# A change to a kernel

A Trainium2 kernel in raw Bass. Each change is traced through the code before it is run; then its result is given, and at the end why.

## The inputs

From the reference program:

~~~python
kernel_name = 'mk_cond_seq_d1_seqx_r2_8b4419'
_drawn_inputs = setup_inputs
def setup_inputs(seed: int=0):
    np.random.seed(seed)
    _w = jnp.asarray
    def _rec_inputs():
        import jax
        import jax.numpy as jnp
        _rk = jax.random.key(seed)
        x = -0.0003929 + 0.9999 * jax.random.normal(jax.random.fold_in(_rk, 1), (4, 1024, 512), jnp.float32)
        _lenS = 1024 - jax.random.randint(jax.random.fold_in(_rk, 7), (4,), 0, max(1, 1024 // 4) + 1, jnp.int32)
        _lenS2 = 1024 - jax.random.randint(jax.random.fold_in(_rk, 8), (4,), 0, max(1, 1024 // 4) + 1, jnp.int32)
        cond_256 = -0.0209273 + 1.04763 * jax.random.normal(jax.random.fold_in(_rk, 11), (4, 128), jnp.float32)
        return (x, cond_256)
    x, cond_256 = _rec_inputs()
    def _L0_cond_setup():
        import jax, jax.numpy as jnp
        import numpy as np
        EPS = 1e-06
        def act_quant(x):
            scale = 127.0 / jnp.clip(jnp.max(jnp.abs(x), axis=-1, keepdims=True), 1e-05, None)
            return jnp.clip(jnp.round(x * scale), -128.0, 127.0) / scale
        def weight_quant(w):
            scale = 1.0 / jnp.clip(jnp.mean(jnp.abs(w)), 1e-05, None)
            return jnp.clip(jnp.round(w * scale), -1.0, 1.0) / scale
        key = jax.random.key(seed)
        k0, k1, k2, k3, k4 = jax.random.split(key, 5)
        B, S, D, FF, C = (4, 2048, 512, 2048, 128)
        return {'x': jax.random.normal(k0, (B, S, D), jnp.float32), 'cond': jax.random.normal(k1, (B, C), jnp.float32), 'norm_w': jax.random.normal(k2, (D, C), jnp.float32) * 0.02, 'up_w': jax.random.normal(k3, (2 * FF, D), jnp.float32) * 0.02, 'down_w': jax.random.normal(k4, (D, FF), jnp.float32) * 0.02}
    _L0_cond_all = _L0_cond_setup()
    _L0_cond_in = {k: v for k, v in _L0_cond_all.items() if k in ('norm_w', 'up_w', 'down_w')}
    del _L0_cond_all
    return {'x': x, 'cond_256': cond_256, 'L0_cond_norm_w': _L0_cond_in['norm_w'], 'L0_cond_up_w': _L0_cond_in['up_w'], 'L0_cond_down_w': _L0_cond_in['down_w']}
def setup_inputs(seed=0):
    import zlib
    import numpy as np
    out = dict(_drawn_inputs(seed))
    spreads = {}
    factors = {}
    for name, (base, spread) in spreads.items():
        noise = np.random.default_rng([zlib.crc32(name.encode()), seed]).standard_normal(out[name].shape)
        drawn = base * np.exp(spread * noise) if base else spread * noise
        out[name] = jnp.asarray(drawn.astype(out[name].dtype))
    for name, factor in factors.items():
        out[name] = (out[name] * factor).astype(out[name].dtype)
    return out
~~~

## The kernel

This version passes the check below. Parts that the changes do not touch are left out, as marked.

~~~python
import math
from contextlib import ExitStack
import concourse.bass as bass
from concourse import mybir
P = 128
Q = 32
ALU = mybir.AluOpType
ACT = mybir.ActivationFunctionType
F32 = mybir.dt.float32
I32 = mybir.dt.int32
FP16 = mybir.dt.float16
BF16 = mybir.dt.bfloat16
FP8 = mybir.dt.float8e4
# ... lines 14 to 26 left out
NOP = 7
def bass_cond_norm_geglu_bitlinear(
    nc: bass.Bass,
    x_rows: bass.AP,
# ... lines 31 to 36 left out
):
    T, D = x_rows.shape
    NB, _, cols = x_cols.shape
    C, B = cond_t.shape
    J = up_t.shape[0]
    KT = D // P
    TB = T // NB
    HB = TB // 2
    TT = TB // P
# ... lines 46 to 48 left out
    WS = 4 * 2 * P
    WL = WA + WS
    PAD = 2 * P
    XO = NOP * 2 * HB
    PER_B = NB // B
    DC = WJ // D
    ND = J // DC
    NJ = NB * J
    LS = 4
    RS = 4
    NV = 3
    NG = 2
    assert C == P and TB == 512 and D == 512 and cols == KT * TB and J == 16 and WJ == DC * D and NB == 8
    x_rows = x_rows.rearrange("(b p i) d -> b p (i d)", p=P, i=TT)
# ... lines 63 to 78 left out
    def made_at(c, k):
        return made_before(c) + made(c).index(k) + 1
    Q_ORDER = [*range(2, J), 0, 1]
    Q_AT = {j: k for k, j in enumerate(Q_ORDER)}
    Q_FIRST = 3
    Q_COUNT = (2,) * 8
    D_AT = 10
    LOAD_DOWN_AT = (10, 10, 11, 11, 11, 12, 12, 14, 15, 16, 17, 17, 18, 18, 18, 19)
    LOW_DOWN_AT = (12, 13, 14, 15, 15, 16, 16, 16, 17, 17, 18, 18, 18, 19, 19, 20)
    NR = 7
    RS_DRAM = 4
# ... lines 90 to 95 stand in the diff
        def sem(name):
            return ctx.enter_context(nc.semaphore(name))
        rs_dram = nc.dram_tensor("rs_dram", [NB, P * TT], F32, kind="Internal").ap()
        lo_dram = nc.dram_tensor("w_lo_dram", [J, P, WL], FP16, kind="Internal").ap()
        w_hi = sb("w_hi", [P, PAD + J * WO], FP16)
        w_lo = sb("w_lo", [P, LS * WL], FP16)
        w_unscale = sb("w_unscale", [P, J], F32)
        h_unscale = sb("h_unscale", [P, J], F32)
        dw_room = sb("dw", [P, J * D], BF16)
        dw = dw_room[:, 0:J * D // 2].bitcast(FP8)
        sums = sb("sums", [P, 2 * WS], F32)
        xt = sb("xt", [P, KT, TB], F32)
        xs = sb("xs", [P, 2, D], F32)
        res = sb("res", [P, 2, D], F32)
        ta = sb("ta", [P, 2, HB], F32)
        tb = sb("tb", [P, 2, HB], F32)
        x_hi = sb("x_hi", [P, 2 * XO], FP16)
        x_lo = sb("x_lo", [P, 2 * XO], FP16)
# ... lines 114 to 117 left out
        q = sb("q", [P, J * TB], FP16)
        raw = [q[:, k * 4 * TB:(k + 1) * 4 * TB].bitcast(F32) for k in range(RS)]
        down_sum_raw = [dw_room[:, k * 2 * WJ:(k + 1) * 2 * WJ].bitcast(F32) for k in range(4)]
        down_raw = [res[:, 0, :], res[:, 1, :], *[sums[:, k * D:(k + 1) * D] for k in range(4)],
                    p5[:].rearrange("p a n -> p (a n)")]
        xs_first = h[:, 8 * TB:12 * TB]
        xs_second = h[:, 12 * TB:16 * TB]
        xs_third = h[:, 16 * TB:18 * TB]
        q_last = w_hi[:, 0:J * TB]
        norm_sb = ta[:].rearrange("p a n -> p (a n)")
        res_late = [ta[:].rearrange("p a n -> p (a n)"), tb[:].rearrange("p a n -> p (a n)"),
                    *[xt[:, k, :] for k in range(KT)]]
        turned = ta[:].rearrange("p a n -> p (a n)")
# ... lines 131 to 136 stand in the diff
        cs_unscale = sb("cs_unscale", [P, 1], F32)
        peak = sb("peak", [P, 3], F32)
        peak_all = sb("peak_all", [P, 3], F32)
        p2 = sb("p2", [P, 3], F32)
        cs_scale = sb("cs_scale", [P, 1], F32)
        w_scale = sb("w_scale", [P, J], F32)
        sumsq = sb("sumsq", [P, TT], F32)
        ms = sb("ms", [P, TT], F32)
        rs = sb("rs", [P, TT], F32)
        rs_t = sb("rs_t", [P, TT], F32)
        dequant = sb("dequant", [P, 2, TT], F32)
# ... lines 148 to 160 left out
        ps_v = ctx.enter_context(nc.psum_tensor("ps_v", [P, NV, TB], F32))
        ps_g = ctx.enter_context(nc.psum_tensor("ps_g", [P, NG, TB], F32))
        ps_y = ctx.enter_context(nc.psum_tensor("ps_y", [P, 2, TB], F32))
        ps_m = ctx.enter_context(nc.psum_tensor("ps_m", [P, TB], F32))
# ... lines 165 to 175 left out
        res_loaded = [sem("res_loaded0"), sem("res_loaded1")]
        y_stored = [sem("y_stored0"), sem("y_stored1")]
# ... lines 178 to 197 left out
        ws_ready = sem("ws_ready")
# ... lines 199 to 223 left out
        gate_ready = sem("gate_ready")
        g_ready = sem("g_ready")
        h_ready = sem("h_ready")
        h_abs_ready = sem("h_abs_ready")
        h_max_ready = sem("h_max_ready")
        max_rows = sem("max_rows")
        row_step = sem("row_step")
        peak_step = sem("peak_step")
        scale_ready = sem("scale_ready")
        dequant_ready = sem("dequant_ready")
# ... lines 234 to 239 stand in the diff
        def by_vector(b):
            return V_FIRST <= b < NB - 1
        def scaled_before(b):
            return sum(1 for k in range(b) if not by_vector(k))
        def dequants(b):
            return sum(TT if by_vector(k) else 1 for k in range(b + 1))
        def spread_rs_at(c):
            return {1: 6, 2: J - 1}.get(c, (c - 1) * J)
        def rsqrt_at(c):
            return {1: 5, 2: 14, 3: J + 14, 4: 2 * J + 13}.get(c, (c - 2) * J + 11)
# ... lines 250 to 268 left out
        def x_part(parts, c, k):
            if c < 2:
                at = (c % 2) * XO + (0 if k in (XB11, XB12) else 2) * TB
                half = 0 if k in (XB11, XB21) else HB
                return parts[:, at:at + 2 * TB].rearrange("p (a n) -> p a n", a=2)[:, :, half:half + HB]
            at = ((c % 2) * NOP + k) * 2 * HB
            return parts[:, at:at + 2 * HB].rearrange("p (a n) -> p a n", a=2)
        def wb(j):
            return PAD + j * WO
        def sum_raw(k):
            place = SUM_PLACE[k]
            if place < 2:
                return sums[:, place * WS:(place + 1) * WS].rearrange("p (a n) -> p a n", a=2)
            half = dw_room[:, J * D // 2:].bitcast(F32)
            return half[:, (place - 2) * WS:(place - 1) * WS].rearrange("p (a n) -> p a n", a=2)
        def sum_loads(k):
            return sum(1 for i in range(k + 1) if SUM_PLACE[i] == SUM_PLACE[k])
        def sum_tile(k):
            return xs[:, k % 2, :].bitcast(FP16)
# ... lines 288 to 291 left out
        def _(sp):
# ... lines 293 to 299 left out
            def load_sum(k):
                user = sum_user(k)
                if user is not None:
                    sp.wait_ge(ws_ready, user + 1)
# ... lines 304 to 308 left out
            def store_sum(k):
                stored, _ = sum_store(k)
                sp.wait_ge(ws_ready, k + 1)
                sp.dma_start(lo_dram[k][:, WA:WL], sum_tile(k)).then_inc(stored, 16)
            def load_lo(n):
                j = n % J
                sp.wait_ge(val_ready, n - LS + 1)
                at = (n % LS) * WL
                if n < 3 * J:
                    sp.wait_ge(lo_stored[j % LS], 16 * (j // LS + 1))
                if in_seven(n):
# ... lines 320 to 322 left out
                    sp.dma_start(w_lo[:, at + PAD:at + WL], lo_dram[j][:, PAD:WL]).then_inc(lo_loaded[n % LS], 16)
                else:
                    sp.dma_start(w_lo[:, at:at + WA], lo_dram[j][:, 0:WA]).then_inc(lo_loaded[n % LS], 16)
# ... lines 326 to 329 left out
            def load_xs(c, i):
# ... lines 331 to 338 left out
                sp.dma_start(xs[:, t % 2, :], x_rows[c][:, i * D:(i + 1) * D]).then_inc(xs_loaded[t % 2], 16)
# ... lines 340 to 345 left out
            def load_late(k):
                c, i = divmod(NB * TT - 6 + k, TT)
                sp.dma_start(res_late[k], x_rows[c][:, i * D:(i + 1) * D]).then_inc(late_loaded[k], 16)
            def store_late(k):
                u = NB * TT - 6 + k
                c, i = divmod(u, TT)
                sp.wait_ge(y_done, u + 1)
                sp.dma_start(out[c][:, i * D:(i + 1) * D], res_late[k]).then_inc(late_stored, 16)
            def load_res(c, i):
                u = y_tile(c, i)
                if u >= 2:
# ... lines 357 to 367 stand in the diff
                sp.dma_start(down_sum_raw[k % 4], down_t[:, k * WJ:(k + 1) * WJ]).then_inc(down_sum_loaded[k % 4], 16)
            def load_down(k):
                if k < 2:
                    sp.wait_ge(d_summed, ND)
                if k == NR - 1:
                    sp.wait_ge(cs_scaled, 2)
                if k >= NR:
                    sp.wait_ge(dw_ready, k - NR + 1)
                sp.dma_start(down_raw[k % NR], down_t[:, k * D:(k + 1) * D]).then_inc(down_loaded[k % NR], 16)
            sp.dma_start(cond_sb, cond_t).then_inc(consts_loaded, 16)
            sp.dma_start(norm_sb, norm_t).then_inc(consts_loaded, 16)
            for half in range(2):
                sp.dma_start(xs_first[:, half * 2 * D:(half + 1) * 2 * D],
                             x_rows[0][:, half * 2 * D:(half + 1) * 2 * D]).then_inc(xs_first_loaded[half], 16)
# ... lines 382 to 386 left out
            sp.dma_start(xs_second, x_rows[1]).then_inc(xs_second_loaded, 16)
            for n in range(NJ):
                b, j = divmod(n, J)
                if b == 0:
# ... lines 391 to 395 left out
                    if j == 3:
                        sp.dma_start(xs_third, x_rows[2][:, 0:2 * D]).then_inc(xs_third_loaded, 16)
# ... lines 398 to 410 left out
                if n == J - 2:
                    load_xt(2)
                if j == 0 and 2 <= b < NB - 1:
                    load_xt(b + 1)
                for c in range(3, NB):
                    for i in range(TT):
                        if n == squares_at(c, i) - 1:
                            load_xs(c, i)
                for c in range(RS_DRAM, NB):
                    if n == rsqrt_at(c) + rs_away(c):
# ... lines 421 to 432 stand in the diff
                        sp.wait_ge(scale_rows, NB - 1)
                    load_late(2 * (j - 4))
                    load_late(2 * (j - 4) + 1)
                if n + 3 >= J and n + 3 < NJ:
                    load_lo(n + 3)
            store_y(NB - 2, 0)
            store_y(NB - 2, 1)
            for k in range(5):
                store_late(k)
            for half in range(2):
                sp.wait_ge(y_done, NB * TT + half)
                sp.dma_start(out[NB - 1][:, (TT - 1) * D + half * D // 2:(TT - 1) * D + (half + 1) * D // 2],
                             res_late[5][:, half * D // 2:(half + 1) * D // 2]).then_inc(late_stored, 16)
            for k in range(2):
                sp.wait_ge(y_stored[k], (NB * TT - 6) // 2 * 16)
            sp.wait_ge(late_stored, 7 * 16)
        @block.tensor
        def _(pe):
            met = set()
            def product(n, op, xop, bank, half, start=False):
                b, j = divmod(n, J)
                if (b, xop) not in met:
                    met.add((b, xop))
                    pe.wait_ge(x_hi_ready, made_at(b, xop))
                    pe.wait_ge(x_lo_ready, made_at(b, xop))
                to = bank[:, half * HB:(half + 1) * HB]
                for kt in range(2):
# ... lines 460 to 462 left out
                    pe.matmul(to, w_hi[:, wh:wh + P], hi, start=start and kt == 0, stop=False, skip_group_check=True)
                    pe.matmul(to, w_hi[:, wh:wh + P], lo, start=False, stop=False, skip_group_check=True)
                    last = pe.matmul(to, w_lo[:, wl:wl + P], hi, start=False, stop=(kt == 1), skip_group_check=True)
                return last
            def plain(n, op, xops, bank, start=False):
                b, j = divmod(n, J)
                for xop in xops:
                    if (b, xop) not in met:
                        met.add((b, xop))
                        pe.wait_ge(x_hi_ready, made_at(b, xop))
                        pe.wait_ge(x_lo_ready, made_at(b, xop))
                for kt in range(2):
# ... lines 475 to 478 left out
                    pe.matmul(bank, w_hi[:, wh:wh + P], hi, start=start and kt == 0, stop=False)
                    pe.matmul(bank, w_hi[:, wh:wh + P], lo, start=False, stop=False)
                    last = pe.matmul(bank, w_lo[:, wl:wl + P], hi, start=False, stop=not start and kt == 1)
                return last
            def direct_first(n):
                b, j = divmod(n, J)
# ... lines 485 to 511 left out
            def first_pair(n):
                pe.wait_ge(lo_loaded[n % LS], 16 * ((n - J) // LS + 1))
                if n < 3 * J:
                    pe.wait_ge(ws_ready, n % J + 1)
                if n >= NV:
                    pe.wait_ge(h_ready, n - NV + 1)
                bank = ps_v[:, n % NV, :]
                product(n, OA11, XB11, bank, 0, start=True)
                product(n, OS1, XT1, bank, 1).then_inc(pair_ready, 1)
# ... lines 521 to 526 left out
            def gates(n):
                bank = ps_g[:, n % NG, :]
                product(n, OA12, XB21, bank, 0)
                product(n, OS4, XB22, bank, 1).then_inc(gate_ready, 1)
# ... lines 531 to 533 left out
            def turn(k, column):
                return pe.transpose(ps_y[:, 1, k * P:(k + 1) * P], column.to_broadcast([P, P]), ident[:])
            def turn_peak(j):
# ... lines 537 to 539 left out
                pe.matmul(ps_y[:, 1, (j % 2) * P:(j % 2 + 1) * P], peak_top[:, j % 2:j % 2 + 1].to_broadcast([P, P]),
# ... lines 541 to 544 left out
            def spread_rs(c):
# ... lines 546 to 548 left out
                if c >= 3:
                    pe.wait_ge(q_ready, (c - 2) * J)
                for i in range(TT):
                    last = pe.transpose(ps_m[:, i * P:(i + 1) * P], rs[:, i:i + 1].to_broadcast([P, P]), ident[:])
                last.then_inc(rs_rows, 1)
            def turn_max(b):
                pe.wait_ge(h_max_ready, (b + 1) * J)
                pe.wait_ge(xn_ready, min(b + 3, RS_DRAM) * KT)
                pe.wait_ge(q_ready, b * J)
                for i in range(TT):
                    last = pe.transpose(ps_m[:, i * P:(i + 1) * P], h_max[:, i * P:(i + 1) * P], ident[:])
                last.then_inc(max_rows, 1)
            def spread_scale(b):
                pe.wait_ge(scale_ready, scaled_before(b) + 1)
                for i in range(TT):
                    last = pe.transpose(ps_m[:, i * P:(i + 1) * P], row_scale[:, i:i + 1].to_broadcast([P, P]), ident[:])
                last.then_inc(scale_rows, 1)
            def down(b, i):
                if i == 0:
                    pe.wait_ge(q_ready, (b + 1) * J)
                    if b == 0:
                        pe.wait_ge(dw_ready, J)
                if y_tile(b, i) >= 2:
                    pe.wait_ge(y_done, y_tile(b, i) - 1)
                for j in range(J):
# ... lines 574 to 579 stand in the diff
                                 start=True, stop=True)
            last.then_inc(cs_matmul, 1)
            pe.wait_ge(ident_ready, 3)
            pe.wait_ge(cs_peak, 1)
            turn(2, peak[:, 2:3]).then_inc(cs_rows, 1)
            keep_busy(32)
            pe.wait_ge(cs_step, 2)
            pe.wait_ge(w_peak, 1)
            keep_busy(6)
            turn_peak(0)
            spread_rs(0)
# ... lines 591 to 597 left out
            pe.wait_ge(w_ready, 1)
            keep_busy(8)
            for n in range(NJ + 1):
                b, j = divmod(n, J)
                seven, seven_before = n < NJ and in_seven(n), n >= 1 and in_seven(n - 1)
                if seven:
                    first_pair(n)
                elif n < NJ:
                    direct_first(n)
                if seven_before:
                    third(n - 1)
# ... lines 609 to 614 stand in the diff
                    fourth(n - 1)
                if n < NJ and not seven:
                    direct_second(n)
                if b == 0 and j + 2 < J:
                    turn_peak(j + 2)
                if n == NJ:
                    break
                if n == D_AT:
                    pe.wait_ge(d_sum_ready, 1)
                    pe.transpose(ps_y[:, 0, 0:P], d_sum[:].to_broadcast([P, P]), ident[:]).then_inc(d_rows, 1)
# ... lines 625 to 635 stand in the diff
            down(NB - 2, 1)
            turn_max(NB - 1)
            down(NB - 2, 2)
            spread_scale(NB - 1)
            down(NB - 2, 3)
            banks = [ps_v[:, 0, :], ps_v[:, 1, :], ps_v[:, 2, :], ps_g[:, 0, 0:D // 2], ps_g[:, 1, 0:D // 2]]
            def last_down(j, i):
                first, end = (0, D) if i < TT - 1 else (0, D // 2) if i == TT - 1 else (D // 2, D)
                k = min(i, TT - 1)
                return pe.matmul(banks[i], q_last[:, j * TB + k * P:j * TB + (k + 1) * P],
                                 dw[:, j * D + first:j * D + end], start=(j == 0), stop=(j == J - 1))
            for j in range(J - 4):
                pe.wait_ge(q_ready, (NB - 1) * J + j + 1)
                for i in range(TT + 1):
                    last_down(j, i)
            for i in range(TT + 1):
                for j in range(J - 4, J):
                    if i == 0:
                        pe.wait_ge(q_ready, (NB - 1) * J + j + 1)
                    last = last_down(j, i)
                last.then_inc(y_ready, 1)
        @block.scalar
        def _(act):
            def copies(n):
                act.wait_ge(pair_ready, sevens(n) + 1)
                act.wait_ge(g_ready, n - NG + 1)
                act.copy(ps_g[:, n % NG, 0:HB], ps_v[:, n % NV, 0:HB]).then_inc(pair_copied, 1)
# ... lines 663 to 668 stand in the diff
                    act.wait_ge(w_unscaled, 2 * (n + 1))
                if n >= 3:
                    act.wait_ge(h_max_ready, n - 2)
                act.activation(g[:, n % 3, :], ps_g[:, n % NG, :], ACT.Gelu,
                               scale=w_unscale[:, n % J:n % J + 1]).then_inc(g_ready, 1)
            def absolute(n):
                b, j = divmod(n, J)
                at = h_home(b, j) * TB
                act.wait_ge(h_ready, n + 1)
                act.activation(g[:, n % 3, :], h[:, at:at + TB], ACT.Abs).then_inc(h_abs_ready, 1)
            def square(c, i):
# ... lines 680 to 682 left out
                if c == 0:
                    act.wait_ge(xs_first_loaded[i // 2], 16)
                    tile = xs_first[:, i * D:(i + 1) * D]
                elif c == 1:
                    act.wait_ge(xs_second_loaded, 16)
                    tile = xs_second[:, i * D:(i + 1) * D]
                elif c == 2 and i < 2:
                    act.wait_ge(xs_third_loaded, 16)
                    tile = xs_third[:, i * D:(i + 1) * D]
# ... lines 692 to 696 left out
            def order_rs(c):
                act.wait_ge(rs_loaded, 16 * (c - RS_DRAM + 1))
                act.copy(xs[:, 1, :].rearrange("p (i q) -> p i q", i=TT),
                         xs[:, 0, :].rearrange("p (q i) -> p i q", i=TT)).then_inc(rs_rows, 1)
            def high(c, k):
# ... lines 702 to 709 left out
                act.copy(x_part(x_hi, c, k), operand(k)).then_inc(x_hi_ready, 1)
# ... lines 711 to 725 left out
            def sum_down(k):
# ... lines 727 to 729 left out
                act.activation(res[:, k % 2, :].bitcast(BF16), down_sum_raw[k % 4], ACT.Abs,
                               accum_out=d_sums[:, k:k + 1]).then_inc(d_summed, 1)
            def low_down(k):
                act.wait_ge(d_pass, 2 * k + 2)
                act.activation(dw[:, k * D:(k + 1) * D], down_raw[k % NR], ACT.Copy, bias=-ROUND,
                               saturate=False).then_inc(dw_ready, 1)
            square(0, 0)
            square(0, 1)
            square(0, 2)
            weight_bound(0)
            weight_high(0)
            high(0, XB11)
            high(0, XB12)
            weight_bound(1)
            high(0, XB21)
# ... lines 745 to 750 stand in the diff
                    if j + 1 < J:
                        weight_high(j + 1)
                    if j + 2 < J:
                        weight_bound(j + 2)
                    if n >= 1:
                        gelu(n - 1)
                if n >= 2:
                    absolute(n - 2)
                if 1 <= n < NJ + 1 and b >= 1:
                    gelu(n - 1)
# ... lines 761 to 796 left out
        def _(pool):
            pool.memset(ident[:], 0.0).then_inc(ident_ready, 1)
            pool.wait_ge(ident_ready, 1)
            pool.affine_select(out=ident[:], in_=ident[:], compare_op=ALU.not_equal, fill=1.0, base=0,
# ... lines 801 to 803 left out
            def sum_weights(k):
                a21, a22, a11, a12 = [sum_raw(k)[:, i // 2, (i % 2) * 2 * P:(i % 2 + 1) * 2 * P] for i in range(4)]
                pool.wait_ge(sum_loaded[SUM_PLACE[k]], sum_loads(k) * 16)
                pool.tensor_tensor(a22, a21, a22, ALU.add).then_inc(s_step, 1)
                pool.wait_ge(s_step, 4 * k + 1)
                pool.tensor_tensor(a21, a11, a21, ALU.subtract).then_inc(s_step, 1)
                pool.wait_ge(s_step, 4 * k + 2)
                pool.tensor_tensor(a11, a22, a11, ALU.subtract).then_inc(s_step, 1)
                pool.wait_ge(s_step, 4 * k + 3)
                pool.tensor_tensor(a12, a12, a11, ALU.subtract).then_inc(s_step, 1)
# ... lines 814 to 827 left out
            def quantize_down(k):
                part = down_raw[k % NR]
                pool.wait_ge(down_loaded[k % NR], (k // NR + 1) * 16)
                pool.tensor_scalar(part, part, d_scale[:], ROUND, ALU.mult, ALU.add).then_inc(d_pass, 1)
                pool.wait_ge(d_pass, 2 * k + 1)
                pool.tensor_scalar(part, part, ROUND + 1.0, ROUND - 1.0, ALU.min, ALU.max).then_inc(d_pass, 1)
            def low_first(k):
                pool.wait_ge(x_hi_ready, made_at(0, k))
                pool.wait_ge(x_lo_ready, made_at(0, k) - 1)
                pool.tensor_tensor(x_part(x_lo, 0, k), operand(k), x_part(x_hi, 0, k),
                                   ALU.subtract).then_inc(x_lo_ready, 1)
# ... lines 839 to 842 left out
            low_first(XB22)
            for n in range(J):
                if n + 1 < J:
                    weight_unscale(n + 1)
                if n + 2 < J:
                    weight_clamp(n + 2)
                if n == D_AT + 1:
                    pool.wait_ge(d_scale_ready, 1)
                if D_AT + 1 <= n:
                    quantize_down(n - D_AT - 1)
            for k in range(J - D_AT - 1, J):
# ... lines 854 to 859 stand in the diff
                a, p = peak_all[:, slot:slot + 1], p2[:, slot:slot + 1]
                dve.wait_ge(step, count)
                dve.tensor_scalar(p.bitcast(I32), a.bitcast(I32), EXPONENT, None, ALU.bitwise_and).then_inc(step, 1)
                dve.wait_ge(step, count + 1)
                return dve.tensor_scalar(scale.bitcast(I32), p.bitcast(I32), -1.0,
                                         float((254 << 23) + int(math.log2(top)) * (1 << 23)), ALU.mult, ALU.add)
            def weight_scale(j):
                slot = j % 2
                dve.wait_ge(w_rows, j + 1)
                dve.tensor_reduce(peak_all[:, slot:slot + 1], ps_y[:, 1, slot * P:(slot + 1) * P], AX.X,
# ... lines 870 to 873 left out
            def weight_low(j):
# ... lines 875 to 879 left out
                dve.scalar_tensor_tensor(out=w_lo[:, (j % LS) * WL:(j % LS) * WL + WA], in0=raw[j % RS],
                                         scalar=w_scale[:, j:j + 1], in1=w_hi[:, wb(j) - PAD:wb(j) - PAD + WA],
                                         op0=ALU.mult, op1=ALU.subtract).then_inc(w_ready, 1)
            def sum_low(k):
# ... lines 884 to 888 left out
                dve.scalar_tensor_tensor(out=sum_tile(k).rearrange("p (a n) -> p a n", a=2), in0=sum_raw(k),
                                         scalar=w_scale[:, k:k + 1],
                                         in1=w_hi[:, wb(k) + WA - PAD:wb(k) + WO].rearrange("p (a n) -> p a n", a=2),
                                         op0=ALU.mult, op1=ALU.subtract).then_inc(ws_ready, 1)
            def rsqrt(c):
                base = c * RS_STEPS
# ... lines 895 to 900 left out
                dve.tensor_scalar(ms[:], sumsq[:], 1.0 / D, EPS, ALU.mult, ALU.add).then_inc(rs_step, 1)
                dve.wait_ge(rs_step, base + 1)
                dve.tensor_scalar(rs_t[:].bitcast(I32), ms[:].bitcast(I32), 1, None,
                                  ALU.logical_shift_right).then_inc(rs_step, 1)
                dve.wait_ge(rs_step, base + 2)
                dve.tensor_scalar(rs[:].bitcast(I32), rs_t[:].bitcast(I32), -1.0, float(RSQRT_SEED),
                                  ALU.mult, ALU.add).then_inc(rs_step, 1)
                dve.wait_ge(rs_step, base + 3)
                for k in range(3):
                    dve.tensor_tensor(rs_t[:], rs[:], rs[:], ALU.mult).then_inc(rs_step, 1)
                    dve.wait_ge(rs_step, base + 3 * k + 4)
                    dve.scalar_tensor_tensor(out=rs_t[:], in0=rs_t[:], scalar=-0.5, in1=ms[:],
                                             op0=ALU.mult, op1=ALU.mult).then_inc(rs_step, 1)
                    dve.wait_ge(rs_step, base + 3 * k + 5)
                    last = dve.scalar_tensor_tensor(out=rs[:], in0=rs_t[:], scalar=1.5, in1=rs[:],
                                                    op0=ALU.add, op1=ALU.mult)
                    if k < 2:
                        last.then_inc(rs_step, 1)
                        dve.wait_ge(rs_step, base + 3 * k + 6)
                    else:
                        last.then_inc(rs_ready, 1)
            def norm(c, kt):
                dve.wait_ge(rs_rows, c + 1)
                dve.wait_ge(xt_loaded, (c + 1) * 16)
                at = kt * B + c // PER_B
                rows = ps_m[:] if c < RS_DRAM else xs[:, 1, :]
                dve.scalar_tensor_tensor(out=xt[:, kt, :], in0=xt[:, kt, :], scalar=cs[:, at:at + 1], in1=rows,
                                         op0=ALU.mult, op1=ALU.mult).then_inc(xn_ready, 1)
            def difference(c, k):
                before = (c - 2) * 4
                if k == XT1:
# ... lines 932 to 934 left out
                    dve.tensor_tensor(ta[:], xt[:, 0:2, HB:TB], xt[:, 0:2, 0:HB], ALU.subtract).then_inc(t_ready, 1)
                elif k == XT2:
# ... lines 937 to 940 left out
                    dve.tensor_tensor(tb[:], xt[:, 2:4, HB:TB], ta[:], ALU.subtract).then_inc(t_ready, 1)
                elif k == XT3:
                    dve.wait_ge(t_ready, before + 1)
                    dve.tensor_tensor(xt[:, 0:2, HB:TB], xt[:, 2:4, HB:TB], xt[:, 0:2, HB:TB],
                                      ALU.subtract).then_inc(t_ready, 1)
                else:
                    dve.wait_ge(t_ready, before + 2)
                    dve.wait_ge(x_lo_ready, made_at(c, XT1))
                    dve.tensor_tensor(ta[:], xt[:, 2:4, 0:HB], tb[:], ALU.subtract).then_inc(t_ready, 1)
            def low(c, k):
# ... lines 951 to 953 left out
                dve.tensor_tensor(x_part(x_lo, c, k), operand(k), x_part(x_hi, c, k),
                                  ALU.subtract).then_inc(x_lo_ready, 1)
            def seed_gate(n):
                dve.wait_ge(u2_ready, sevens(n) + 1)
                dve.tensor_tensor(ps_g[:, n % NG, HB:TB], ps_v[:, n % NV, 0:HB], p5[:, sevens(n) % 2, :],
                                  ALU.add).then_inc(g_seeded, 1)
            def second_val(n):
                dve.wait_ge(u3_ready, sevens(n) + 1)
                dve.tensor_tensor(ps_v[:, n % NV, HB:TB], ps_v[:, n % NV, 0:HB], p5[:, sevens(n) % 2, :],
                                  ALU.add).then_inc(v2_ready, 1)
            def hidden(n):
                b, j = divmod(n, J)
                at = h_home(b, j) * TB
                dve.wait_ge(val_ready, n + 1)
                dve.wait_ge(g_ready, n + 1)
                if b >= 1 and j >= 2:
                    dve.wait_ge(q_ready, (b - 1) * J + Q_AT[j] + 1)
                if b >= 2 and j < 2:
                    dve.wait_ge(q_ready, (b - 2) * J + Q_AT[j] + 1)
                dve.scalar_tensor_tensor(out=h[:, at:at + TB], in0=ps_v[:, n % NV, :],
                                         scalar=h_unscale[:, j:j + 1], in1=g[:, n % 3, :],
                                         op0=ALU.mult, op1=ALU.mult).then_inc(h_ready, 1)
            def peak_of(n):
                b, j = divmod(n, J)
# ... lines 978 to 993 left out
            def spread_peaks(b):
                base = (b - V_FIRST) * PEAK_STEPS
                dve.wait_ge(peak_step, base + 1)
                for k in range(1, TT):
                    dve.tensor_copy(peak_rows[0:Q, k, :], peak_rows[k * Q:(k + 1) * Q, 0, :]).then_inc(peak_step, 1)
                dve.wait_ge(peak_step, base + 4)
# ... lines 1000 to 1002 left out
                dve.wait_ge(peak_step, base + 5)
                dve.tensor_scalar(row_peak[0:Q, :], row_peak[0:Q, :], CLIP * STEP16, None, ALU.max).then_inc(peak_step, 1)
                dve.wait_ge(peak_step, base + 6)
                dve.reciprocal(row_inv, row_peak[0:Q, :]).then_inc(peak_step, 1)
                dve.wait_ge(peak_step, base + 7)
                dve.wait_ge(scale_rows, b)
                dve.tensor_scalar(scale_all[0:Q, :], row_inv, QMAX * STEP16, None, ALU.mult).then_inc(peak_step, 1)
                dve.wait_ge(peak_step, base + 8)
                for k in range(1, TT):
                    dve.tensor_copy(scale_all[k * Q:(k + 1) * Q, :], scale_all[0:Q, :]).then_inc(peak_step, 1)
                dve.wait_ge(peak_step, base + 11)
                dve.wait_ge(xn_ready, min(b + 3, NB) * KT)
                dve.wait_ge(q_ready, b * J)
                dve.transpose(ps_m[:], scale_all.unsqueeze(2).to_broadcast([P, TB // Q, Q])).then_inc(scale_rows, 1)
            def row_scales(b):
                base = 3 * scaled_before(b)
# ... lines 1019 to 1021 left out
                dve.wait_ge(row_step, base + 1)
                dve.tensor_scalar(row_max, row_max, CLIP * STEP16, None, ALU.max).then_inc(row_step, 1)
                dve.wait_ge(row_step, base + 2)
                dve.reciprocal(row_rec, row_max).then_inc(row_step, 1)
                dve.wait_ge(row_step, base + 3)
                dve.tensor_scalar(row_scale, row_rec, QMAX * STEP16, None, ALU.mult).then_inc(scale_ready, 1)
            def row_dequant(b):
                if b == 0:
                    dve.wait_ge(d_step, 5)
                if not by_vector(b):
                    dve.tensor_scalar(dequant[:, b % 2, :], row_max, 1.0 / QMAX / STEP16 ** 2, d_mean[:], ALU.mult,
                                      ALU.mult).then_inc(dequant_ready, 1)
                else:
                    for k in range(TT):
                        dve.tensor_scalar(dequant[k * Q:(k + 1) * Q, b % 2, :],
                                          row_peak[0:Q, :].rearrange("p (i k) -> p k i", k=TT)[:, k, :], 1.0 / QMAX / STEP16 ** 2,
                                          d_mean[0:Q, :], ALU.mult, ALU.mult).then_inc(dequant_ready, 1)
            def quantized(b, j, to):
                at = h_home(b, j) * TB
                dve.wait_ge(scale_rows, b + 1)
                if 1 <= b < NB - 1:
                    dve.wait_ge(y_ready, b * TT)
# ... lines 1044 to 1049 stand in the diff
                if late >= 0:
                    dve.wait_ge(late_loaded[late], 16)
                    tile = res_late[late]
# ... lines 1053 to 1060 stand in the diff
            dve.tensor_reduce(peak[:, 2:3], cs_raw, AX.X, ALU.max, apply_absolute_value=True).then_inc(cs_peak, 1)
            dve.wait_ge(cs_rows, 1)
            dve.tensor_reduce(peak_all[:, 2:3], ps_y[:, 1, 2 * P:3 * P], AX.X, ALU.max).then_inc(cs_step, 1)
            dve.wait_ge(cs_step, 2)
            dve.tensor_scalar(peak_all[:, 2:3], peak_all[:, 2:3], 2.0 ** -100, 2.0 ** 110, ALU.max,
                              ALU.min).then_inc(cs_step, 1)
            power_of_two(2, cs_step, 3, X_TOP, cs_scale[:]).then_inc(cs_scaled, 1)
            dve.tensor_scalar(cs_unscale[:], p2[:, 2:3], 1.0 / (W_TOP * X_TOP), None, ALU.mult).then_inc(cs_step, 1)
            dve.wait_ge(cs_scaled, 1)
            dve.tensor_scalar(cs[:], cs_raw, cs_scale[:], None, ALU.mult).then_inc(cs_scaled, 1)
            for i in range(3, TT):
                tile = xs_first[:, i * D:(i + 1) * D]
# ... lines 1073 to 1086 left out
            for n in range(NJ + 2):
                b, j = divmod(n, J)
# ... lines 1089 to 1094 left out
                if b == 0:
                    if j + 1 < J:
                        weight_low(j + 1)
                    if n == D_AT:
                        dve.wait_ge(d_summed, ND)
                        dve.tensor_reduce(d_sum[:], d_sums[:], AX.X, ALU.add).then_inc(d_sum_ready, 1)
# ... lines 1101 to 1109 left out
                    if j == 12:
                        low(1, XB21)
                        low(1, XB22)
                if 1 <= n < NJ + 1 and in_seven(n - 1):
                    second_val(n - 1)
                k = j - Q_FIRST
                tiles = []
                if 1 <= b < NB and 0 <= k < len(Q_COUNT):
                    tiles = Q_ORDER[sum(Q_COUNT[:k]):sum(Q_COUNT[:k + 1])]
                for t in tiles:
# ... lines 1120 to 1129 stand in the diff
                    dve.wait_ge(d_rows, 1)
                    dve.tensor_copy(d_one[:], ps_y[:, 0, 0:1]).then_inc(d_step, 1)
                    dve.wait_ge(d_step, 1)
                    dve.tensor_scalar(ps_y[:, 0, 0:P], ps_y[:, 0, 0:P], d_one[:], None,
                                      ALU.subtract).then_inc(d_step, 1)
                    dve.wait_ge(d_step, 2)
                    dve.tensor_reduce(d_total[:], ps_y[:, 0, 0:P], AX.X, ALU.add).then_inc(d_step, 1)
                    dve.wait_ge(d_step, 3)
                    dve.scalar_tensor_tensor(out=d_total[:], in0=d_one[:], scalar=float(P), in1=d_total[:],
                                             op0=ALU.mult, op1=ALU.add).then_inc(d_step, 1)
                    dve.wait_ge(d_step, 4)
                    dve.tensor_scalar(d_mean[:], d_total[:], 1.0 / (J * P * D), CLIP, ALU.mult,
# ... lines 1142 to 1172 left out
            residual(NB - 2, 0, ps_y[:, 0, :])
            row_scales(NB - 1)
            row_dequant(NB - 1)
            residual(NB - 2, 1, ps_y[:, 1, :])
            for j in range(J):
                quantized(NB - 1, j, q_last)
            residual(NB - 2, 2, ps_y[:, 0, :])
            residual(NB - 2, 3, ps_y[:, 1, :])
            for i in range(TT - 1):
                residual(NB - 1, i, ps_v[:, i, :])
            dve.wait_ge(late_loaded[5], 16)
            for half in range(2):
                cols = slice(half * D // 2, (half + 1) * D // 2)
                dve.wait_ge(y_ready, NB * TT + half)
                dve.scalar_tensor_tensor(out=res_late[5][:, cols], in0=ps_g[:, half, 0:D // 2],
                                         scalar=dequant[:, (NB - 1) % 2, TT - 1:TT], in1=res_late[5][:, cols],
                                         op0=ALU.mult, op1=ALU.add).then_inc(y_done, 1)
def kernel(x, cond_256, L0_cond_norm_w, L0_cond_up_w, L0_cond_down_w):
# ... lines 1191 to 1196 left out
    S0, S1, D = x.shape
    FF = down.shape[1]
    TB, KT, J = 512, D // 128, FF // 128
    rows = x.reshape(S0 * S1, D)
    laid = {
        "x_rows": rows,
# ... lines 1203 to 1206 left out
        "down_t": down.reshape(D, J, 128).transpose(2, 1, 0).reshape(128, J * D),
# ... lines 1208 to 1218 left out
~~~

## The check

Each version is built for the chip and then run in the instruction-level simulator with its race detector on. The run must end, and the outputs must be finite and agree with the reference within bounds. A version can fail by a data race, a semaphore race, a deadlock, NaN or inf, wrong values, a read of memory that it has not written, or a refusal by the build. The simulator fills memory that was never written with NaN and refuses most reads of bytes that still belong to an earlier tile. The race detector takes semaphore waits and drains, with what follows from them, as order. Queue order serves between TensorE's matmuls and transposes, except in the row-tile case below; on another engine it does not order a compute instruction's write after an earlier compute instruction's read, whatever the distance. It also counts as data races, when nothing orders them, two engines on one PSUM bank and 32-partition quadrant, reads included; two matmuls from different row tiles of one tiling mode into one bank and quadrant; and two Pool instructions in which different Q7 cores both read or both write the same 16 partitions, the cores being counted from each operand's start partition. A wait on an engine's compute instruction covers its earlier compute instructions. Most reads of SBUF or PSUM bytes last written under another tensor's name are refused, padding included.

## Change 1, to the kernel above

~~~diff
--- before.py
+++ after.py
@@ -90,6 +90,20 @@
     V_FIRST = 2
     def h_home(b, j):
         return J + j if j < 2 and b % 2 == 1 else j
+    D_SEVEN = range(2, NB - 2)
+    D_START = 11
+    HD = D // 2
+    NK = J // 2
+    K_ORDER = [*range(1, NK), 0]
+    PAIR = ((0, 2), (1, 3))
+    def d_index(b):
+        return b - D_SEVEN[0]
+    def d_chunk(n, since):
+        b, j = divmod(n - since, J)
+        b -= 1
+        return [(c, p) for c, p, at in ((b, 0, D_START), (b, 1, D_START + 4)) if c in D_SEVEN and j == at]
+    def y_row(b, k):
+        return PAIR[k // 2][k % 2] if b in D_SEVEN else k
     with ExitStack() as ctx:
         def sb(name, shape, dt):
             return ctx.enter_context(nc.sbuf_tensor(name, shape, dt))
@@ -131,6 +145,12 @@
         peak_rows = tb[:, 0, 0:TB // Q * TT].rearrange("p (k t) -> p k t", k=TT)
         row_inv = tb[0:Q, 1, 0:TB // Q]
         scale_all = tb[:, 1, TB // Q:2 * (TB // Q)]
+        d_t = dw_room[:, J * D // 2:].bitcast(FP8).rearrange("p (t k n) -> p t k n", t=4, k=NK)
+        d_b = dw.rearrange("p (k o h n) -> p k o h n", k=NK, o=2, h=2)
+        d_s1 = sums[:, 0:WS].bitcast(FP16).rearrange("p (r k n) -> p r k n", r=2, k=NK)
+        d_s2 = sums[:, WS:2 * WS].bitcast(FP16).rearrange("p (r k n) -> p r k n", r=2, k=NK)
+        q_parts = q[:].rearrange("p (k o h r n) -> p k o h r n", k=NK, o=2, h=2, r=2)
+        d_copy = [sums[:, p * WS // 2:p * WS // 2 + HD] for p in range(2)]
         cond_sb = p5[:, 0, 0:B]
         cs_raw = p5[:, 1, 0:KT * B]
         cs = sb("cs", [P, KT * B], F32)
@@ -234,6 +254,15 @@
         scale_rows = sem("scale_rows")
         q_ready = sem("q_ready")
         y_ready = sem("y_ready")
+        dt_step = sem("dt_step")
+        ds_step = sem("ds_step")
+        ds4_ready = sem("ds4_ready")
+        dp_ready = sem("dp_ready")
+        dp_copied = sem("dp_copied")
+        du2_ready = sem("du2_ready")
+        dg_seeded = sem("dg_seeded")
+        du3_ready = sem("du3_ready")
+        dv2_ready = sem("dv2_ready")
         y_done = sem("y_done")
         RS_STEPS = 11
         PEAK_STEPS = 11
@@ -357,11 +386,13 @@
                     sp.wait_ge(y_stored[u % 2], 16 * (u // 2))
                 else:
                     sp.wait_ge(dw_ready, J)
-                sp.dma_start(res[:, u % 2, :], x_rows[c][:, i * D:(i + 1) * D]).then_inc(res_loaded[u % 2], 16)
+                r = y_row(c, i)
+                sp.dma_start(res[:, u % 2, :], x_rows[c][:, r * D:(r + 1) * D]).then_inc(res_loaded[u % 2], 16)
             def store_y(c, i):
                 u = y_tile(c, i)
                 sp.wait_ge(y_done, u + 1)
-                sp.dma_start(out[c][:, i * D:(i + 1) * D], res[:, u % 2, :]).then_inc(y_stored[u % 2], 16)
+                r = y_row(c, i)
+                sp.dma_start(out[c][:, r * D:(r + 1) * D], res[:, u % 2, :]).then_inc(y_stored[u % 2], 16)
             def load_down_sum(k):
                 if k >= 4:
                     sp.wait_ge(d_summed, k - 3)
@@ -421,12 +452,24 @@
                         store_rs(c)
                     if n == rsqrt_at(c) + rs_away(c) + 1:
                         load_rs(c)
-                if b >= 1 and j in (14, 15):
+                if b >= 1 and b - 1 not in D_SEVEN and j in (14, 15):
                     load_res(b - 1, j - 14)
-                if b >= 2 and j < 4:
+                if b >= 2 and b - 2 not in D_SEVEN and j < 4:
                     if j in (1, 2):
                         load_res(b - 2, j + 1)
                     store_y(b - 2, j)
+                if b - 1 in D_SEVEN and j == 5:
+                    load_res(b - 1, 0)
+                    load_res(b - 1, 1)
+                if b - 1 in D_SEVEN and j == 15:
+                    store_y(b - 1, 0)
+                    store_y(b - 1, 1)
+                if b - 2 in D_SEVEN and j == 0:
+                    load_res(b - 2, 2)
+                    load_res(b - 2, 3)
+                if b - 2 in D_SEVEN and j == 3:
+                    store_y(b - 2, 2)
+                    store_y(b - 2, 3)
                 if b == NB - 1 and j in (4, 5, 6):
                     if j == 4:
                         sp.wait_ge(x_lo_ready, made_before(NB))
@@ -574,6 +617,37 @@
                     last = pe.matmul(ps_y[:, i % 2, :], q[:, j * TB + i * P:j * TB + (i + 1) * P],
                                      dw[:, j * D:(j + 1) * D], start=(j == 0), stop=(j == J - 1))
                 last.then_inc(y_ready, 1)
+            def d_product(to, left, right, start=False):
+                for k in range(NK):
+                    last = pe.matmul(to, left[:, k, :], right[:, k, :], start=start and k == 0, stop=k == NK - 1,
+                                     skip_group_check=True)
+                return last
+            def d_low(half):
+                return ps_y[:, 0, half * HD:(half + 1) * HD]
+            def d_high(half):
+                return ps_y[:, 1, half * HD:(half + 1) * HD]
+            def d_pair(b, p):
+                x = d_index(b)
+                if x == 0 and p == 0:
+                    pe.wait_ge(dt_step, 4)
+                pe.wait_ge(ds_step, 3 * NK * (x + 1))
+                pe.wait_ge(y_done, b * TT + 2 * p)
+                d_product(d_low(0), q_parts[:, :, 0, 0, p, :], d_b[:, :, 0, 0, :], start=True)
+                d_product(d_low(1), d_s1[:, p], d_t[:, 0], start=True).then_inc(dp_ready, 1)
+            def d_second(b, p):
+                pe.wait_ge(dp_copied, 2 * (2 * d_index(b) + p + 1))
+                d_product(d_low(0), d_s2[:, p], d_t[:, 1]).then_inc(du2_ready, 1)
+            def d_first_gate(b, p):
+                d_product(d_high(0), q_parts[:, :, 1, 0, p, :], d_b[:, :, 1, 0, :])
+            def d_third(b, p):
+                pe.wait_ge(dg_seeded, 2 * d_index(b) + p + 1)
+                d_product(d_low(0), q_parts[:, :, 0, 1, p, :], d_t[:, 2]).then_inc(du3_ready, 1)
+            def d_second_gate(b, p):
+                pe.wait_ge(ds4_ready, 2 * d_index(b) + p + 1)
+                d_product(d_high(1), q_parts[:, :, 0, 0, p, :], d_b[:, :, 1, 1, :]).then_inc(y_ready, 1)
+            def d_fourth(b, p):
+                pe.wait_ge(dv2_ready, 2 * d_index(b) + p + 1)
+                d_product(d_low(0), q_parts[:, :, 1, 1, p, :], d_t[:, 3]).then_inc(y_ready, 1)
             pe.wait_ge(consts_loaded, 32)
             for kt in range(KT):
                 last = pe.matmul(ps_y[:, 0, kt * B:(kt + 1) * B], norm_sb[:, kt * P:(kt + 1) * P], cond_sb,
@@ -609,6 +683,12 @@
                     gates(n - 1)
                 if n == 2 * J:
                     down(b - 2, 0)
+                for c, p in d_chunk(n, 1):
+                    d_second(c, p)
+                for c, p in d_chunk(n, 2):
+                    d_third(c, p)
+                for c, p in d_chunk(n, 3):
+                    d_fourth(c, p)
                 if seven:
                     second(n)
                 if seven_before:
@@ -625,11 +705,17 @@
                 for c in range(1, RS_DRAM):
                     if n == spread_rs_at(c):
                         spread_rs(c)
-                if b >= 2 and j < 3:
+                for c, p in d_chunk(n, 0):
+                    d_pair(c, p)
+                for c, p in d_chunk(n, 1):
+                    d_first_gate(c, p)
+                for c, p in d_chunk(n, 2):
+                    d_second_gate(c, p)
+                if b >= 2 and b - 2 not in D_SEVEN and j < 3:
                     down(b - 2, j + 1)
                 if 1 <= b and j == 2 and not by_vector(b - 1):
                     spread_scale(b - 1)
-                if b >= 1 and j == J - 1 and n + 1 != 2 * J:
+                if b >= 1 and b - 1 not in D_SEVEN and j == J - 1 and n + 1 != 2 * J:
                     down(b - 1, 0)
                 if 1 <= b and j == 1 and not by_vector(b - 1):
                     turn_max(b - 1)
@@ -663,6 +749,10 @@
                 if sevens(n) >= 2:
                     act.wait_ge(v2_ready, sevens(n) - 1)
                 act.copy(p5[:, sevens(n) % 2, :], ps_v[:, n % NV, HB:TB]).then_inc(pair_copied, 1)
+            def d_copies(b, p):
+                act.wait_ge(dp_ready, 2 * d_index(b) + p + 1)
+                act.copy(ps_y[:, 1, 0:HD], ps_y[:, 0, 0:HD]).then_inc(dp_copied, 1)
+                act.copy(d_copy[p], ps_y[:, 0, HD:D]).then_inc(dp_copied, 1)
             def gelu(n):
                 act.wait_ge(gate_ready, n + 1)
                 if n < J:
@@ -745,6 +835,8 @@
             high(0, XB22)
             for n in range(NJ + 2):
                 b, j = divmod(n, J)
+                for c, p in d_chunk(n, 1):
+                    d_copies(c, p)
                 if n < NJ and in_seven(n):
                     copies(n)
                 if b == 0:
@@ -854,6 +946,38 @@
                 quantize_down(k)
             for k in range(J):
                 sum_weights(k)
+            def down_terms():
+                b11, b12, b21, b22 = [d_b[:, :, i // 2, i % 2, :] for i in range(4)]
+                pool.wait_ge(ws_ready, J)
+                pool.tensor_tensor(d_t[:, 0], b12, b11, ALU.subtract, saturate=False).then_inc(dt_step, 1)
+                pool.wait_ge(dt_step, 1)
+                pool.tensor_tensor(d_t[:, 1], b22, d_t[:, 0], ALU.subtract, saturate=False).then_inc(dt_step, 1)
+                pool.tensor_tensor(d_t[:, 2], b22, b12, ALU.subtract, saturate=False).then_inc(dt_step, 1)
+                pool.wait_ge(dt_step, 2)
+                pool.tensor_tensor(d_t[:, 3], b21, d_t[:, 1], ALU.subtract, saturate=False).then_inc(dt_step, 1)
+            def sum_tokens(b, k):
+                x = d_index(b)
+                base = 3 * (NK * x + K_ORDER.index(k))
+                a11, a21, a22 = q_parts[:, k, 0, 0], q_parts[:, k, 0, 1], q_parts[:, k, 1, 1]
+                pool.wait_ge(q_ready, b * J + Q_AT[2 * k + 1] + 1)
+                if x >= 1:
+                    pool.wait_ge(dv2_ready, 2 * x)
+                pool.tensor_tensor(d_s1[:, :, k, :], a21, a22, ALU.add).then_inc(ds_step, 1)
+                pool.wait_ge(ds_step, base + 1)
+                pool.tensor_tensor(a21, a11, a21, ALU.subtract).then_inc(ds_step, 1)
+                pool.tensor_tensor(d_s2[:, :, k, :], d_s1[:, :, k, :], a11, ALU.subtract).then_inc(ds_step, 1)
+            def sum_last(b, p):
+                x = d_index(b)
+                pool.wait_ge(dp_ready, 2 * x + p + 1)
+                pool.wait_ge(ds_step, 3 * NK * (x + 1))
+                pool.tensor_tensor(q_parts[:, :, 0, 0, p, :], q_parts[:, :, 1, 0, p, :], d_s2[:, p],
+                                   ALU.subtract).then_inc(ds4_ready, 1)
+            down_terms()
+            for b in D_SEVEN:
+                for k in K_ORDER:
+                    sum_tokens(b, k)
+                for p in range(2):
+                    sum_last(b, p)
         @block.vector
         def _(dve):
             def power_of_two(slot, step, count, top, scale):
@@ -1044,6 +1168,7 @@
                 dve.tensor_tensor(to[:, j * TB:(j + 1) * TB], h[:, at:at + TB], ps_m[:], ALU.mult).then_inc(q_ready, 1)
             def residual(b, i, bank):
                 u = y_tile(b, i)
+                r = y_row(b, i)
                 late = u - (NB * TT - 6)
                 dve.wait_ge(y_ready, u + 1)
                 dve.wait_ge(dequant_ready, dequants(b))
@@ -1053,8 +1178,14 @@
                 else:
                     dve.wait_ge(res_loaded[u % 2], 16 * (u // 2 + 1))
                     tile = res[:, u % 2, :]
-                dve.scalar_tensor_tensor(out=tile, in0=bank, scalar=dequant[:, b % 2, i:i + 1],
+                dve.scalar_tensor_tensor(out=tile, in0=bank, scalar=dequant[:, b % 2, r:r + 1],
                                          in1=tile, op0=ALU.mult, op1=ALU.add).then_inc(y_done, 1)
+            def d_seed(b, p):
+                dve.wait_ge(du2_ready, 2 * d_index(b) + p + 1)
+                dve.tensor_tensor(ps_y[:, 1, HD:D], ps_y[:, 0, 0:HD], d_copy[p], ALU.add).then_inc(dg_seeded, 1)
+            def d_second_low(b, p):
+                dve.wait_ge(du3_ready, 2 * d_index(b) + p + 1)
+                dve.tensor_tensor(ps_y[:, 0, HD:D], ps_y[:, 0, 0:HD], d_copy[p], ALU.add).then_inc(dv2_ready, 1)
             dve.wait_ge(cs_matmul, 1)
             dve.tensor_scalar(cs_raw, ps_y[:, 0, 0:KT * B], 1.0, None, ALU.add).then_inc(cs_step, 1)
             dve.wait_ge(cs_step, 1)
@@ -1120,10 +1251,18 @@
                     quantized(b - 1, t, q)
                 if n >= 2:
                     peak_of(n - 2)
-                if b >= 2 and j < 4 and n < NJ:
+                if b >= 2 and b - 2 not in D_SEVEN and j < 4 and n < NJ:
                     residual(b - 2, j, ps_y[:, j % 2, :])
+                for c, p in d_chunk(n, 3):
+                    residual(c, 2 * p, ps_y[:, 1, :])
                 if n < NJ and in_seven(n):
                     seed_gate(n)
+                for c, p in d_chunk(n, 1):
+                    d_seed(c, p)
+                for c, p in d_chunk(n, 2):
+                    d_second_low(c, p)
+                for c, p in d_chunk(n, 3):
+                    residual(c, 2 * p + 1, ps_y[:, 0, :])
                 if 1 <= b < NB and j == 2 and by_vector(b - 1):
                     spread_peaks(b - 1)
                 if n == D_AT + 1:
~~~

### Trace

1. The hunks in order.
- Helpers: `D_SEVEN` = 2..5, `HD` = 256, `NK` = 8, `K_ORDER` = 1..7,0, `d_chunk`, `y_row`.
- Views: `d_t` (upper half of `dw_room`, fp8), `d_b` (of `dw`), `d_s1`, `d_s2`, `d_copy` (in `sums`), `q_parts` (of `q`).
- Nine new semaphores, `dt_step` to `dv2_ready`.
- `load_res`, `store_y`: row `y_row(c, i)`; new schedule for blocks 2..5.
- PE: seven products into `ps_y` banks 0 and 1; `down` skipped for blocks 2..5.
- ACT: `d_copies` reads bank 0, writes bank 1 and `d_copy[p]`.
- Pool: `down_terms`, `sum_tokens`, `sum_last`.
- DVE: `residual` uses `r`; `d_seed`, `d_second_low`; new placement.

2. Timing. `d_chunk(n, since)` gives block c, p=0 at n - since = (c+1)·16+11 and p=1 at (c+1)·16+15. For c=2: `d_pair(2,0)` at n=59, `d_second` and `d_first_gate` at 60, `d_third` and `d_second_gate` at 61, `d_fourth` at 62; p=1 runs 63..66. For c=5: 107..110 and 111..114, below NJ=128.

3. Sizes. `raw` slices and `sums[:, k * D:(k + 1) * D]` for four k fit `sums` of 2·WS = 2048 fp32, WS = 1024. `d_s1` is fp32 columns 0..1023, 2048 fp16 = r 2 × k 8 × n 128. So `d_s1[:, 0]` is fp32 columns 0..511 and `d_s1[:, 1]` is 512..1023. `d_copy[0]` is columns 0..255 and `d_copy[1]` is 512..767, each aliasing `d_s1[:, p]`. `d_t` is 8192 fp8 = 4 × 8 × 256. `q_parts` has n = 8192/64 = 128. All views stay under their parent's name and no space is added.

4. Are the accumulation flags in bank 0 right? `d_pair` issues
`d_product(d_low(0), q_parts[:, :, 0, 0, p, :], d_b[:, :, 0, 0, :], start=True)` and then
`d_product(d_low(1), d_s1[:, p], d_t[:, 0], start=True)`.
Both halves lie in `ps_y[:, 0, :]`, 512 fp32, one bank, all 128 partitions. The Trainium skill, PSUM — Partial Sum Buffer, states that a starting matmul clears the written-bits of the whole bank on the quadrants it writes, not the data, and that a later matmul without start overwrites where the bit is clear. After the first product, columns 0..255 hold P1 with bits set. The k=0 matmul of the second product clears the bits of columns 0..511 and sets only 256..511. P1 stays as data, so `d_copies` still reads it correctly. At n=60 `d_second` runs `d_product(d_low(0), d_s2[:, p], d_t[:, 1])` with start False: its k=0 matmul finds the bits clear and overwrites P1. Columns 0..255 then hold P6 instead of U2 = P1 + P6. The up-projection pattern in `first_pair` starts only its first product: `product(n, OS1, XT1, bank, 1)` has no start. `d_seed` (U2 + P5), `d_second_low` and `d_fourth` all lose P1, so three of four quadrants of each pair in blocks 2..5 are wrong by a full-size term, finite, on every schedule.

5. Bank 1. `d_first_gate` and `d_second_gate` accumulate without start onto values seeded by ACT and DVE, which leave the bits alone. The last PE group in bank 1 before n=59 is `down(1, 3)` at n=50, all 512 columns, bits set. Accumulation onto the seeds holds, and no start touches bank 1 again until `down(6, 1)`.

6. Do two engines meet on a bank? Bank 0: ACT reads wait `dp_ready`; `d_second` waits `dp_copied >= 2*(2x+p+1)`, both copies; `d_seed` waits `du2_ready`; `d_third` waits `dg_seeded`; `d_second_low` waits `du3_ready`; `d_fourth` waits `dv2_ready`; the second residual waits `y_ready >= u+1`. That chain is closed. Bank 1: ACT's write follows `d_pair`'s wait `y_done >= b*TT + 2p`, which covers the earlier residual reads. DVE's `d_seed` writes `ps_y[:, 1, HD:D]` after `du2_ready`, while PE's `d_first_gate` writes `ps_y[:, 1, 0:HD]` with no wait and no increment of its own, issued after `d_second` at n=60.

7. Is that pair ordered? On DVE at n=60, `seed_gate(60)` precedes `d_seed` and waits `u2_ready`, from `second(60)`, which PE issues before `d_first_gate(2,0)` at the end of iteration 60. `second_val(59)` waits `u3_ready` of n=59, earlier still. Nothing DVE waits on before `d_seed` comes after `d_first_gate`. In the other direction, `d_first_gate` has no wait. PE's waits before it in iteration 60: `first_pair(60)` waits `h_ready >= 58`, earlier than `d_seed`. `fourth(59)` is partly left out; `second_val(59)` precedes `d_seed` on DVE. `dg_seeded` is first waited in `d_third` at n=61, after `d_first_gate`. `hidden` placement is in left-out lines 1089 to 1094, and needs only `val_ready`, `g_ready` of earlier steps at that point. The passing analogue differs: `gates(n-1)` runs in the next iteration after `third(n-1)`, behind the seed. Here `d_first_gate` comes one iteration earlier than `d_third`. PE write to columns 0..255 and DVE write to columns 256..511 of bank 1, same quadrants, stand unordered: a bank conflict that the detector counts, first at block 2, p=0.

8. Pool. In `sum_tokens`, `a21 = a11 - a21` waits `ds_step >= base+1` after the read of `a21`; the third op reads `d_s1` behind the same wait. `q_ready >= b*J + Q_AT[2k+1] + 1` covers both tiles 2k and 2k+1, which are adjacent in `Q_ORDER` (k=0 gives 16). `dv2_ready >= 2x` covers the last read of `d_copy`. `sum_last` overwrites a11 after `dp_ready`, which covers P1's reads. `down_terms` waits `ws_ready >= J` before overwriting the `sum_raw` half; its read of `dw` has no printed `dw_ready` wait, and whether the chain through `load_sum` in left-out lines 304 to 308 carries it cannot be seen. All operands are SBUF; fp8 outputs carry `saturate=False` as `low_down` needs, with values within ±3·ROUND-free integers, exact in fp8.

9. Reuse of `q`. `quantized(3, ·)` starts at n=67 after `y_ready >= 12`, given by `d_fourth(2,1)` at n=66; that also follows `ds4_ready` for both `sum_last` writes. No cycle forms: `d_pair(2,0)` at 59 needs `ds_step >= 24`, needing `q_ready` from n=51..58.

10. Residual loads. `load_res(2,0/1)` at n=53, stores at 63 after `y_done` 9, 10 from n=62; loads 2, 3 at 64 wait those stores; residuals at 66; stores at 67. Rows: `y_row` gives 0, 2, 1, 3, matching bank 1 = token tile p and bank 0 = tile p+2. Counts of `y_ready` stay four per block.

11. Weighing. Two faults stand. The missing order between `d_first_gate` and `d_seed` on bank 1 is structural and is met at n=60, during the run; the lost P1 from the second `start=True` shows only at the final comparison. The forecast is that the detector stops the run on the bank 1 conflict, with wrong values next should an unprinted wait order that pair.

Verdict before the run: it fails with a data race (chance of passing: 2 in 100).

### Result

The version failed with a data race.

~~~text
PsumBankConflict: PSUM bank conflict (core 0): DVE WRITE(ps_y) and the earlier PE WRITE(ps_y) both use PSUM bank 6, partitions 0-31, and nothing orders them: the earlier instruction is PE instruction #2288 and engine DVE is only synchronized with PE instructions through #2274.
Prior Instruction I-3357 :  PE Matmult out=[dt.float32@ps_y_set+512:[[1024, 128], [1, 256]]] in=[dt.float8e4@dw_set+7680:[[16384, 128], [1, 256]], dt.float16@q_set+7680:[[8192, 128], [1, 128]]] start_tensor_calc=False stop_tensor_calc=True tile_size=(128, 128) tile_position=(0, 0) 
Current Instruction I-10585 : DVE TensorTensor wait:S[du2_ready]>=1 out=[dt.float32@ps_y_set+768:[[1024, 128], [1, 256]]] in=[dt.float32@ps_y_set:[[1024, 128], [1, 256]], dt.float32@sums_set:[[2048, 128], [1, 256]]] op=AluOpType.add  update:S[dg_seeded]++1
~~~

## Trying a fix

Step 7 found the reported conflict: PE #2288 is `d_first_gate`, the DVE write waiting `du2_ready` is `d_seed`, and bank 6 is bank 1 of `ps_y`. The gate belongs behind `d_third`'s `dg_seeded` wait. Step 4's lost P1 needs its second `start=True` removed.

~~~diff
--- before.py
+++ after.py
@@ -634,5 +634,5 @@
                 pe.wait_ge(y_done, b * TT + 2 * p)
                 d_product(d_low(0), q_parts[:, :, 0, 0, p, :], d_b[:, :, 0, 0, :], start=True)
-                d_product(d_low(1), d_s1[:, p], d_t[:, 0], start=True).then_inc(dp_ready, 1)
+                d_product(d_low(1), d_s1[:, p], d_t[:, 0]).then_inc(dp_ready, 1)
             def d_second(b, p):
                 pe.wait_ge(dp_copied, 2 * (2 * d_index(b) + p + 1))
@@ -708,5 +708,5 @@
                 for c, p in d_chunk(n, 0):
                     d_pair(c, p)
-                for c, p in d_chunk(n, 1):
+                for c, p in d_chunk(n, 2):
                     d_first_gate(c, p)
                 for c, p in d_chunk(n, 2):
~~~

Both gates now follow `d_third`, whose wait covers `d_seed`; `y_ready` still follows both. Without the second start, P5 overwrites cleared bits in its half and P6 adds to P1. No semaphore count or space changes, and no wait cycle is added. The remaining risk is a later fault in `sum_last`, the residuals or left-out lines that the stop at block 2 hid. The printed orders and products recount correctly, so passing is likely. Chance of passing: 87 in 100.

The patched version passed the check.

The pass confirms that the two edits together satisfy the detector and the comparison; neither hunk was run alone, and the patched version was not run on a chip. The move cures the conflict by a real wait. It gives up the overlap of `d_first_gate` with `d_seed` and keeps all seven products. Raising `du2_ready` on the last matmul of `d_first_gate`, not of `d_second`, would also order the pair; this was not run.

## Why change 1 failed

The deciding rule is that two engines may not access one PSUM bank and 32-partition quadrant unordered, even at disjoint columns; the check and the Trainium skill, PSUM — Partial Sum Buffer, both state it. Before the change, the printed matmuls that fill these banks in the main loop from block 1 on are those of `down`, behind a wait on `y_done` from the third tile on. In block 0, `turn_peak` and the transpose of `d_sum` write there too. The older `gates` is likely ordered by `third`, whose body is left out.

By that page a chip is harmed if the two writes overlap in time: `PSUM_COLLISION` is raised, and a colliding VectorE write is mostly dropped (not run).

The trace in hindsight. Steps 6 and 7 decided it, naming the very pair and trip. Three side statements are false. Step 3, "`raw` slices ... fit `sums`": `raw` is a view of `q`. Step 8, "within ±3": with ternary weights `d_t[:, 0]` reaches ±2, `d_t[:, 1]` ±3 and `d_t[:, 3]` ±4. Step 7, "needs only `val_ready`, `g_ready`": the printed `hidden` also waits `q_ready`, which `quantized` raises on the same engine, so the conclusion is untouched. Step 7 rested on left-out lines (`in_seven`, `third`, `fourth`, the placement of `hidden`), step 10 on `y_tile`. The message settles step 11's doubt: no unprinted wait orders the pair. The patched version adds no `dw_ready` wait and passes the detector, which settles step 8's doubt for the check. Step 4's fault follows from the printed flags; the failing run stopped before the comparison, so its wrong values were not seen.

To carry over. When a matmul group is placed into one part of a PSUM bank that VectorE or ScalarE reads or writes in any part of the same quadrant, check that a semaphore wait or a drain, with what follows from it, orders the two in one direction, since disjoint columns of one bank and quadrant still conflict. A wait on an earlier matmul's increment does not cover matmuls issued after it.
